# A change to a kernel

A Trainium2 kernel in raw Bass. Each change is traced through the code before it is run; then its result is given, and at the end why.

## The inputs

From the reference program:

~~~python
kernel_name = 'mk_seq_postln_d1_jaxref_r4_96e495'
~~~

The reference program's inputs, by name, type and shape:

~~~text
L0_attn_hidden_states: float32 [8, 512, 256]
L0_attn_w_qkv: float32 [1024, 256]
L0_attn_w_gated: float32 [512, 256]
L0_attn_w_proj: float32 [256, 512]
L0_attn_decay: float32 [8]
L0_ffn_gate_w: float32 [8, 256]
L0_ffn_fc1_w: float32 [8, 1024, 256]
L0_ffn_fc1_b: float32 [8, 1, 1024]
L0_ffn_fc2_w: float32 [8, 1024, 256]
L0_ffn_fc2_b: float32 [8, 1, 256]
~~~

## The kernel

This version passes the check below. Parts that the changes do not touch are left out, as marked.

~~~python
from contextlib import ExitStack
import numpy as np
import concourse.bass as bass
from concourse import mybir
from concourse.alu_op_type import AluOpType as ALU
F32 = mybir.dt.float32
F32R = mybir.dt.float32r
BF16 = mybir.dt.bfloat16
I32 = mybir.dt.int32
U32 = mybir.dt.uint32
ACT = mybir.ActivationFunctionType
AX = mybir.AxisListType.X
P = 128
B, T, D = 8, 512, 256
NH, DK, DV = 8, 32, 64
VD = NH * DV
NC = T // P
N = B * T
TILES = N // P
KD = D // P
E, H, TOPK = 8, 1024, 2
CAP = TOPK * N // E
SLOTS = E * CAP
HB = H // P
UT = 512
UM = UT // P
UNITS = SLOTS // UT
EPS = 1e-5
SKIP = 65536.0
LASTLAG = 3
def need(eng, sem, value):
    if not isinstance(value, int) or value > 0:
        eng.wait_ge(sem, value)
def hold(eng, sem, value, held):
    if not isinstance(value, int) or value > 0:
        eng.wait_ge(sem, value)
        eng.sem_inc(held, 1)
class Chunk:
    def __init__(self, b, c, lag=0):
        self.c = (c - lag) % NC
        self.b = b + (c - lag) // NC
        self.n = self.b * NC + self.c
        self.live = not isinstance(self.n, int) or 0 <= self.n < TILES
        self.par = self.c % 2
    def uses(self):
        return self.b * (NC // 2) + self.c // 2
def steps(eng, step):
    for b in range(2):
        for c in range(NC):
            step(b, c)
    with eng.Fori(2, B - 1) as b:
        for c in range(NC):
            step(b, c)
    for c in range(NC):
# ... lines 55 to 61 stand in the diff
        def sem(name):
            return top.enter_context(nc.semaphore(name))
        def sb(name, shape, dt=F32, ctx=top):
            return ctx.enter_context(nc.sbuf_tensor(name, shape, dt))
        decay_rows = dram("decay_rows", [NH, 512])
        x1_rows = dram("x1_rows", [N, D])
        acc_rows = dram("acc_rows", [N + CAP, D])
        slot_ids = dram("slot_ids", [TOPK * SLOTS, 2])
        count = sb("count", [P, TOPK * E])
        const = sb("const", [P, consts.shape[1]])
        landing = sb("landing", [P, KD * H + HB * D])
        w1_raw = landing[:, 0:KD * H].rearrange("p (k n) -> p k n", k=KD)
        w2_raw = landing[:, KD * H:].rearrange("p (k n) -> p k n", k=HB)
        expert_in = sem("expert_in")
        act_held, dve_held, pool_held = (sem(f"{x}_held") for x in ("act", "dve", "pool"))
        ident = const[:, 0:128]
        iota8 = const[:, 256:272].rearrange("p (j e) -> p j e", e=E)
        sign2 = const[:, 272:274]
        off2 = const[:, 274:276]
        token0 = const[:, 276:284].rearrange("p (c j) -> p c j", j=2)
        slot_no = const[:, 284:348].rearrange("p (e k) -> p e k", e=E)
# ... lines 83 to 89 stand in the diff
    ident, iota8, sign2, off2, token0 = (v[k] for k in ("ident", "iota8", "sign2", "off2", "token0"))
    before = const[:, 128:256]
    with ExitStack() as ctx:
        def sb(name, shape, dt=F32):
            return ctx.enter_context(nc.sbuf_tensor(name, shape, dt))
        def psum(name, shape):
            return ctx.enter_context(nc.psum_tensor(name, shape, F32))
        W3 = 2 * D + 2 * VD
        w_hi, w_lo = (sb(f"w_{x}", [P, KD, W3], F32R) for x in ("hi", "lo"))
        wp_hi, wp_lo = (sb(f"wp_{x}", [P, VD // P, D + E], F32R) for x in ("hi", "lo"))
        w_raw = raw[:, 0:KD * W3].rearrange("p (k n) -> p k n", k=KD)
        wp_raw = raw[:, KD * W3:KD * W3 + VD * 2].rearrange("p (k n) -> p k n", n=D)
        gw = sb("gw", [P, KD, E])
        gw_mid = sb("gw_mid", [P, KD, E])
        gx_hi, gx_lo = (sb(f"gx_{x}", [P, KD, E], F32R) for x in ("hi", "lo"))
        mean_of = sb("mean_of", [P, P])
        cos_t = sb("cos_t", [P, NC, 2 * D])
        sin_t = sb("sin_t", [P, NC, 2 * D])
        drow = sb("drow", [NH, 512])
        dpow = sb("dpow", [NH, 8])
        fade = sb("fade", [P, NH, P])
        fade_q = sb("fade_q", [P, 2, P])
        fade_k = fade[:, :, P - 1:P]
        fade_c = fade_q[:, :, P - 1]
        vmean = sb("vmean", [P, KD, NH])
        half_neg = sb("half_neg", [P, NH])
        before_b = sb("before_b", [P, P], BF16)
        ones_b = sb("ones_b", [P, P], BF16)
        token = sb("token", [P, NC, TOPK, 2])
        blank = sb("blank", [P, 2 * P])
        xt_raw = sb("xt_raw", [P, NC, KD, P])
        xt_hi, xt_lo = (sb(f"xt_{x}", [P, NC, KD, P], F32R) for x in ("hi", "lo"))
        x_tok = sb("x_tok", [P, NC, D])
        rot_a = sb("rot_a", [P, 2 * D])
        rot_b = sb("rot_b", [P, 2 * D])
        qk = sb("qk", [P, 2, 2 * D])
        k_fade = sb("k_fade", [P, 2, D])
        qk_t = sb("qk_t", [P, 2, 4, P])
        q_fade = sb("q_fade", [P, 2, 2, P])
        v_pad = sb("v_pad", [P, 2, NH, P])
        probs = sb("probs", [P, 2, NH, P])
        gate = sb("gate", [P, 2, VD])
        state = sb("state", [P, 2, 2, 4 * DV])
        state_c = sb("state_c", [P, 2, 2, DV])
        square = sb("square", [P, VD])
        ssum = sb("ssum", [P, 2, NH])
        svar = sb("svar", [P, NH])
        srstd = sb("srstd", [P, 2, NH])
        normed = sb("normed", [P, VD])
        gated = sb("gated", [P, 2, VD])
        gt_hi, gt_lo = (sb(f"gt_{x}", [P, VD // P, P], F32R) for x in ("hi", "lo"))
        z = sb("z", [P, 2, D])
        zstat = sb("zstat", [P, 2, 6])
        zmean = sb("zmean", [P, 2, 2])
        zvar = sb("zvar", [P, 1])
        zrstd = sb("zrstd", [P, 2, 1])
        zshift = sb("zshift", [P, 2, 1])
        x1 = sb("x1", [P, 2, D])
        best = sb("best", [P, 8])
        besti = sb("besti", [P, 8], U32)
        limit = sb("limit", [P, TOPK * E])
        hot = sb("hot", [P, 2, TOPK * E], BF16)
        place = sb("place", [P, TOPK * E])
        over = sb("over", [P, TOPK * E])
        slot_f = sb("slot_f", [P, 2])
        slot = sb("slot", [P, 2, 2], I32)
        ps_qk = psum("ps_qk", [P, 512])
        ps_t = psum("ps_t", [P, 512])
        ps_mix = psum("ps_mix", [P, 2048])
        ps_g, ps_v = ps_mix[:, 1024:1536], ps_mix[:, 1536:2048]
# ... lines 160 to 169 stand in the diff
        spread_set setup_step qk_sum kfade_done svar_done srstd_done zvar_done zrstd_done zshift_done state_c_done
        slot_done token_set spare_set""".split()
        s = {k: sem(k) for k in names}
        w_in, w_hi_done, w_lo_done = ([sem(f"{x}{j}") for j in range(4)] for x in ("w_in", "w_hi_done", "w_lo_done"))
        rope_in = [sem(f"rope_in{c}") for c in range(NC)]
        xt_in = [sem(f"xt_in{c}") for c in range(NC)]
        xk_in = [sem(f"xk_in{c}") for c in range(NC)]
        x1_saved = [sem(f"x1_saved{c}") for c in range(2)]
        ids_sent = [sem(f"ids_sent{c}") for c in range(NC)]
        col = [slice(512 * j, 512 * j + 512) for j in range(3)]
        parts = [(w_raw[:, :, c], w_hi[:, :, c], w_lo[:, :, c]) for c in col]
        parts.append((wp_raw, wp_hi[:, :, 0:D], wp_lo[:, :, 0:D]))
        wp_rows = probs[:, 1, :, :].rearrange("p h t -> p (h t)").rearrange("p (k n) -> p k n", k=KD)
        block = ctx.enter_context(nc.Block())
        @block.sync
        def _(sp):
            def load_columns(m):
                need(sp, s["xlo_done"], m.n - NC + 1)
                sp.dma_start(xt_raw[:, m.c], xT[:, :, bass.ds(m.n * P, P)]).then_inc(xt_in[m.c], 16)
            def load_rows(m):
                need(sp, s["z_done"], m.n - NC + 1)
                sp.dma_start(x_tok[:, m.c, :], xk[bass.ds(m.n * P, P), :]).then_inc(xk_in[m.c], 16)
            def load_rope(c):
                for t, row in ((cos_t, 0), (sin_t, 1)):
                    sp.dma_start(t[:, c, :], rope[row][:, c, :]).then_inc(rope_in[c], 16)
            sp.dma_start(dpow[:, 0:1], decay).then_inc(s["decay_in"], 16)
            load_columns(Chunk(0, 0))
            for j in (0, 1, 2):
                sp.dma_start(w_raw[:, :, col[j]], wT[:, :, col[j]]).then_inc(w_in[j], 16)
            sp.dma_start(const[:, :], consts).then_inc(s["const_in"], 16)
            sp.dma_start(gw[:, :, :], gwT).then_inc(s["gw_in"], 16)
            load_rope(0)
# ... lines 202 to 208 stand in the diff
            sp.dma_start(probs[:, 0], bass.AP(rows, 257, [[1, P], [512, NH], [1, P]])).then_inc(s["fades_in"], 16)
            for j in range(4):
                sp.dma_start(fade_q[DK * j:DK * j + DK, :, :],
                             bass.AP(rows, 512 * j + 128, [[0, DK], [2048, 2], [1, P]])).then_inc(s["fades_in"], 16)
            for c in range(2, NC):
                load_columns(Chunk(0, c))
            for c in range(1, NC):
                load_rope(c)
            for c in range(NC):
                load_rows(Chunk(0, c))
            sp.wait_ge(s["zero_set"], 2)
            for j in range(TOPK):
                half = slot_ids[j * SLOTS:(j + 1) * SLOTS, :].rearrange("(p c) o -> p (c o)", p=P)
                sp.dma_start(half, blank[:, 0:SLOTS * 2 // P]).then_inc(s["ids_set"], 16)
            for j in range(0, CAP, P):
                sp.dma_start(acc_rows[N + j:N + j + P, :], blank[:, :]).then_inc(s["spare_set"], 16)
            def step(b, c):
                m = Chunk(b + 1, c)
                if m.live and Chunk(b, c).live:
                    load_columns(m)
                m = Chunk(b, c, 2)
                if m.live:
                    sp.wait_ge(s["x1_done"], m.n + 1)
                    sp.dma_start(acc_rows[bass.ds(m.n * P, P), :], x1[:, m.par, :]).then_inc(x1_saved[m.par], 16)
                    sp.dma_start(x1_rows[bass.ds(m.n * P, P), :], x1[:, m.par, :]).then_inc(x1_saved[m.par], 16)
                    m = Chunk(m.b + 1, m.c)
                    if m.live:
                        load_rows(m)
# ... lines 237 to 242 stand in the diff
            for k in range(2):
                sp.wait_ge(x1_saved[k], 32 * TILES // 2)
            sp.wait_ge(v["expert_in"], 32)
            sp.wait_ge(s["spare_set"], 16 * CAP // P)
        @block.scalar
        def _(act):
            def split_x(m):
                act.wait_ge(xt_in[m.c], (m.b + 1) * 16)
                need(act, s["y_done"], m.n - NC + 1)
                act.activation(xt_hi[:, m.c], xt_raw[:, m.c], ACT.Copy).then_inc(s["xhi_done"], 1)
            def split_weights(j):
# ... lines 254 to 259 stand in the diff
            act.wait_ge(s["centred"], 1)
            split_weights(1)
            split_x(Chunk(0, 1))
            act.wait_ge(s["small_set"], 3)
            def step(b, c):
                m = Chunk(b, c, 3)
                if m.live:
                    act.wait_ge(s["zshift_done"], m.n + 1)
                    need(act, x1_saved[m.par], m.uses() * 32)
                    act.activation(x1[:, m.par, :], z[:, m.par, :], ACT.Identity, bias=zshift[:, m.par, :],
                                   scale=zrstd[:, m.par, :]).then_inc(s["x1_done"], 1)
                m = Chunk(b, c, 1)
                if m.live:
                    act.wait_ge(s["o_done"], m.n + 1)
                    need(act, s["ssum_done"], m.n)
                    act.activation(square[:, :], ps_o[:, :], ACT.Square, scale=DV ** -0.5).then_inc(s["square_done"], 1)
                m = Chunk(b, c)
                if m.live:
                    act.wait_ge(s["g_done"], m.n + 1)
                    need(act, s["gated_done"], m.n - 1)
                    act.activation(gate[:, m.par, :], ps_g, ACT.Silu).then_inc(s["gate_done"], 1)
                    act.wait_ge(s["v_done"], m.n + 1)
                    need(act, s["o_done"], m.n - 1)
                    vv = v_pad[:, m.par].rearrange("p (a two) (f c) -> p a (two f) c", two=2, c=DV)
                    act.activation(vv[:, :, ::3, :], ps_v.rearrange("p (a f c) -> p a f c", f=2, c=DV), ACT.Copy)\
                       .then_inc(s["v_out"], 1)
                    act.wait_ge(s["t_done"], m.n + 1)
                    need(act, s["s_done"], m.n - 1)
                    need(act, s["qfade_done"], m.b * (NC - 1) + max(m.c - 2, 0))
                    act.activation(qk_t[:, m.par].rearrange("p i t -> p (i t)"), ps_t[:, :], ACT.Copy)\
                       .then_inc(s["t_out"], 1)
                    if isinstance(m.n, int) and m.n == 0:
                        split_x(Chunk(0, 2))
                        split_x(Chunk(0, 3))
# ... lines 294 to 302 stand in the diff
                    need(act, s["y_done"], m.n)
                    act.activation(gt_hi[:, :, :].rearrange("p k t -> p (k t)"), ps_t[:, :], ACT.Copy)\
                       .then_inc(s["ghi_done"], 1)
                m = Chunk(b + 1, c, 2)
                if m.live and Chunk(b, c, 2).live:
                    split_x(m)
                m = Chunk(b, c)
                if m.live and m.c < NC - 1:
                    act.wait_ge(s["state_c_done"], m.b * (NC - 1) + m.c + 1)
                    need(act, s["o_done"], m.n)
                    for j in range(4):
# ... lines 314 to 319 stand in the diff
            def weights_ready(m, j):
                if isinstance(m.n, int) and m.n == 0:
                    pe.wait_ge(w_hi_done[j], 1)
                    pe.wait_ge(w_lo_done[j], 1)
            def three(out_, a_hi, a_lo, b_hi, b_lo, last, first=True):
                pe.matmul(out_, a_hi, b_hi, start=first, stop=False, skip_group_check=True)
                pe.matmul(out_, a_hi, b_lo, start=False, stop=False, skip_group_check=True)
                return pe.matmul(out_, a_lo, b_hi, start=False, stop=last, skip_group_check=True)
            def project(out_, m, col):
                for k in range(KD):
# ... lines 330 to 338 stand in the diff
                    weights_ready(m0, 0)
                    project(ps_qk[:, :], m0, 0).then_inc(s["qk_done"], 1)
                if m1.live:
                    need(pe, s["normed_done"], m1.n)
                    need(pe, s["state_c_done"], m1.b * (NC - 1) + min(m1.c + 1, NC - 1))
                    pe.wait_ge(s["probs_done"], m1.n + 1)
                    pe.wait_ge(s["v_out"], m1.n + 1)
                    for h in range(NH):
                        pair = h // 2
                        o = pe.matmul(ps_o[:, P * pair:P * pair + P], probs[:, m1.par, h, :], v_pad[:, m1.par, h, :],
                                      start=h == 0, stop=(m1.c == 0 and h == NH - 1), skip_group_check=True)
                    if m1.c > 0:
                        pe.wait_ge(s["qfade_done"], m1.b * (NC - 1) + m1.c)
                        pe.wait_ge(s["state_done"], m1.b * (NC - 1) + m1.c)
                        for g in range(2):
                            o = pe.matmul(ps_o[:, 256 * g:256 * g + 256], q_fade[:, m1.par, g, :], state[:, m1.par, g, :],
                                          start=False, stop=g == 1, skip_group_check=True)
                    o.then_inc(s["o_done"], 1)
                if m0.live:
                    need(pe, s["gate_done"], m0.n)
                    need(pe, s["probs_done"], m0.n)
                    weights_ready(m0, 2)
                    project(ps_g, m0, 2 * D + VD).then_inc(s["g_done"], 1)
                if m0.live:
                    need(pe, s["v_out"], m0.n)
                    weights_ready(m0, 1)
                    if isinstance(m0.n, int) and m0.n == 0:
                        for k in ("const_in", "gw_in"):
                            pe.wait_ge(s[k], 16)
                        pe.wait_ge(s["small_set"], 3)
                        pe.wait_ge(s["fixed"], 1)
                        for k in range(KD):
                            o = pe.matmul(ps_y[:, 480:480 + E], mean_of[:, :], gw[:, k, :], start=k == 0, stop=k == KD - 1)
                        o.then_inc(s["gm_done"], 1)
                    project(ps_v, m0, 2 * D).then_inc(s["v_done"], 1)
                    pe.wait_ge(s["qk_sum"], m0.n + 1)
                    need(pe, s["glo_done"], m0.n - 1)
                    need(pe, s["t_out"], m0.n)
                    for i in range(4):
                        o = pe.transpose(ps_t[:, P * i:P * i + P], qk[:, m0.par, P * i:P * i + P], ident)
                    o.then_inc(s["t_done"], 1)
                if m3.live:
                    pe.wait_ge(s["hot_done"], m3.n + 1)
                    if m0.live:
                        pe.wait_ge(s["rotated"], 2 * m0.n + 2)
                    else:
                        pe.wait_ge(s["count_done"], m3.n)
                    pe.matmul(ps_qk[:, 0:16], before_b[:, :], hot[:, m3.par, :], start=True, stop=True)
                    pe.matmul(ps_qk[:, 16:32], ones_b[:, :], hot[:, m3.par, :], start=True, stop=True).then_inc(s["c_done"], 1)
                if m2.live:
                    pe.wait_ge(s["glo_done"], m2.n + 1)
                    need(pe, s["z_done"], m2.n)
                    need(pe, s["besti_done"], m2.n)
                    weights_ready(m2, 3)
                    if isinstance(m2.n, int) and m2.n == 0:
                        pe.wait_ge(s["mixed_hi"], 2)
                        pe.wait_ge(s["mixed_lo"], 2)
                    for k in range(VD // P):
                        three(ps_y[:, 0:D + E], gt_hi[:, k, :], gt_lo[:, k, :], wp_hi[:, k, :], wp_lo[:, k, :],
                              False, k == 0)
                    for k in range(KD):
# ... lines 400 to 405 stand in the diff
                    pe.wait_ge(s["gate_done"], m0.n + 1)
                    for g in range(2):
                        for j in range(4):
                            r = slice(DK * j, DK * j + DK)
                            o = pe.matmul(ps_s[:, j, P * g:P * g + P], qk_t[r, m0.par, 2 + g, :], qk_t[r, m0.par, g, :],
                                          start=True, stop=True)
                    o.then_inc(s["s_done"], 1)
                if m0.live and m0.c < NC - 1:
                    pe.wait_ge(s["kfade_done"], m0.b * (NC - 1) + m0.c + 1)
                    if m1.live:
                        pe.wait_ge(s["normed_done"], m1.n + 1)
                    for g in range(2):
                        for j in range(4):
                            h = 4 * g + j
                            o = pe.matmul(ps_o[DK * j:DK * j + DK, DV * g:DV * g + DV],
                                          k_fade[:, m0.par, DK * h:DK * h + DK],
# ... lines 422 to 434 stand in the diff
                        pe.wait_ge(s["t_out"], m0.n + 1)
                    for i in range(4):
                        o = pe.transpose(ps_t[:, P * i:P * i + P], gated[:, m1.par, P * i:P * i + P], ident)
                    o.then_inc(s["n_done"], 1)
            steps(pe, step)
        @block.vector
        def _(dve):
            def split_x(m):
                dve.wait_ge(s["xhi_done"], m.n + 1)
                dve.tensor_tensor(xt_lo[:, m.c], xt_raw[:, m.c], xt_hi[:, m.c].bitcast(F32), ALU.subtract)\
                   .then_inc(s["xlo_done"], 1)
            passed = [0]
            def chain(instruction):
                instruction.then_inc(s["setup_step"], 1)
                passed[0] += 1
                dve.wait_ge(s["setup_step"], passed[0])
            chain(dve.memset(drow[:, :], 0.0))
            chain(dve.memset(drow[:, 127:128], 1.0))
            dve.wait_ge(s["decay_in"], 16)
            for i in range(7):
                chain(dve.tensor_tensor(dpow[:, i + 1:i + 2], dpow[:, i:i + 1], dpow[:, i:i + 1], ALU.mult))
            for i in range(7):
                w = 1 << i
                chain(dve.tensor_scalar(drow[:, 127 + w:127 + 2 * w], drow[:, 127:127 + w], dpow[:, i:i + 1],
                                             None, ALU.mult))
            chain(dve.tensor_copy(drow[:, 255:256], dpow[:, 7:8]))
            dve.tensor_copy(drow[:, 256:512], drow[:, 0:256][:, ::-1]).then_inc(s["drow_ready"], 1)
            dve.memset(mean_of[:, :], 1.0 / D).then_inc(s["small_set"], 1)
            dve.memset(ones_b[:, :], 1.0)
            def split_weights(j):
                raw, high, low = parts[j]
                dve.wait_ge(w_hi_done[j], 1)
                dve.tensor_tensor(low, raw, high.bitcast(F32), ALU.subtract).then_inc(w_lo_done[j], 1)
            split_x(Chunk(0, 0))
            split_weights(0)
            dve.wait_ge(w_in[1], 16)
            wv = [w_raw[:, k, 2 * D:2 * D + VD].rearrange("p (h c) -> p h c", h=NH) for k in range(KD)]
            for k in range(KD):
                chain(dve.tensor_reduce(vmean[:, k, :], wv[k], AX, ALU.add))
            chain(dve.tensor_scalar(vmean[:, :, :], vmean[:, :, :], 1.0 / DV, None, ALU.mult))
            for k in range(KD):
                o = dve.tensor_tensor(wv[k], wv[k], vmean[:, k, :].unsqueeze(2).to_broadcast([P, NH, DV]), ALU.subtract)
            o.then_inc(s["centred"], 1)
            dve.wait_ge(s["const_in"], 16)
            dve.tensor_copy(before_b[:, :], before).then_inc(s["fixed"], 1)
            chain(dve.tensor_scalar(count[:, 0:E], iota8[:, 0, :], float(CAP), None, ALU.mult))
            chain(dve.tensor_scalar(count[:, E:2 * E], iota8[:, 1, :], -float(CAP), -float(SLOTS + CAP - 1), ALU.mult,
                                    ALU.add))
            chain(dve.tensor_scalar(limit[:, :], count[:, :], float(CAP), None, ALU.add))
            dve.wait_ge(s["centred"], 1)
            split_weights(1)
            dve.wait_ge(s["small_set"], 3)
            def step(b, c):
                m0, m1, m2, m3 = (Chunk(b, c, lag) for lag in range(4))
                if m2.live:
                    dve.wait_ge(s["ghi_done"], m2.n + 1)
                    dve.tensor_tensor(gt_lo[:, :, :].rearrange("p k t -> p (k t)"), ps_t[:, :],
                                      gt_hi[:, :, :].bitcast(F32).rearrange("p k t -> p (k t)"), ALU.subtract)\
                       .then_inc(s["glo_done"], 1)
                if m0.live:
                    dve.wait_ge(s["qk_done"], m0.n + 1)
                    need(dve, s["qk_sum"], m0.n)
                    if isinstance(b, int) and b == 0:
                        dve.wait_ge(rope_in[m0.c], 32)
                    dve.tensor_tensor(rot_a[:, :], ps_qk[:, :], cos_t[:, m0.c, :], ALU.mult).then_inc(s["rotated"], 1)
                    pairs = [t.rearrange("p (f two) -> p f two", two=2)
                             for t in (rot_b[:, :], ps_qk[:, :], sin_t[:, m0.c, :])]
                    dve.tensor_tensor(pairs[0], pairs[1][:, :, ::-1], pairs[2], ALU.mult).then_inc(s["rotated"], 1)
                if isinstance(m0.n, int) and m0.n == 0:
                    split_x(Chunk(0, 1))
                    dve.wait_ge(s["fades_in"], 16 * 5)
                    dve.tensor_copy(fade[:, :, :], probs[:, 0, :, ::-1]).then_inc(s["fade_set"], 1)
                    dve.wait_ge(s["fade_set"], 1)
                    dve.wait_ge(s["gm_done"], 1)
                    dve.tensor_tensor(gw_mid[:, :, :], gw[:, :, :], ps_y[:, 480:480 + E].unsqueeze(1).to_broadcast([P, KD, E]),
                                      ALU.subtract).then_inc(s["gw_centred"], 1)
                if isinstance(m0.n, int) and m0.n == 1:
# ... lines 512 to 522 stand in the diff
                    dve.tensor_reduce(ssum[:, m1.par, :], square[:, :].rearrange("p (h c) -> p h c", h=NH), AX, ALU.add)\
                       .then_inc(s["ssum_done"], 1)
                if m1.live:
                    dve.wait_ge(s["srstd_done"], m1.n + 1)
                    need(dve, s["gated_done"], m1.n)
                    dve.tensor_tensor(normed[:, :].rearrange("p (h c) -> p h c", h=NH),
                                      ps_o[:, :].rearrange("p (h c) -> p h c", h=NH),
                                      srstd[:, m1.par, :].unsqueeze(2).to_broadcast([P, NH, DV]), ALU.mult)\
                       .then_inc(s["normed_done"], 1)
                    dve.wait_ge(s["normed_done"], m1.n + 1)
                    dve.wait_ge(s["gate_done"], m1.n + 1)
                    need(dve, s["n_done"], m1.n - 1)
                    dve.tensor_tensor(gated[:, m1.par, :], normed[:, :], gate[:, m1.par, :], ALU.mult)\
                       .then_inc(s["gated_done"], 1)
                if m3.live:
                    dve.wait_ge(s["c_done"], m3.n + 1)
                    need(dve, s["count_done"], m3.n)
                    dve.tensor_tensor(place[:, :], ps_qk[:, 0:16], count[:, :], ALU.add).then_inc(s["place_sum"], 1)
                    dve.wait_ge(s["place_sum"], m3.n + 1)
                    dve.tensor_tensor(count[:, :], ps_qk[:, 16:32], count[:, :], ALU.add).then_inc(s["count_done"], 1)
                if m2.live:
                    dve.wait_ge(s["y_done"], m2.n + 1)
                    dve.wait_ge(xk_in[m2.c], (m2.b + 1) * 16)
                    need(dve, s["x1_done"], m2.n - 1)
                    dve.tensor_tensor(z[:, m2.par, :], ps_y[:, 0:D], x_tok[:, m2.c, :], ALU.add)\
                       .then_inc(s["z_done"], 1)
                    dve.wait_ge(s["z_done"], m2.n + 1)
                    dve.bn_stats(zstat[:, m2.par, :], z[:, m2.par, :]).then_inc(s["zstat_done"], 1)
                    hold(dve, s["zstat_done"], m2.n + 1, v["dve_held"])
                    dve.bn_aggr(zmean[:, m2.par, :], zstat[:, m2.par, :]).then_inc(s["zmean_done"], 1)
                if m0.live:
                    dve.wait_ge(s["s_done"], m0.n + 1)
                    need(dve, s["o_done"], m0.n - 1)
                    by_row = [a.rearrange("p (g j) t -> p j g t", g=2) for a in (probs[:, m0.par], fade[:, :, :])]
                    dve.tensor_tensor(by_row[0], ps_s[:, :, 0:2 * P].rearrange("p j (g t) -> p j g t", g=2), by_row[1],
                                      ALU.mult).then_inc(s["probs_done"], 1)
                if m0.live and m0.c < NC - 1:
                    dve.wait_ge(s["u_done"], m0.b * (NC - 1) + m0.c + 1)
# ... lines 561 to 570 left out
                if m2.live:
                    dve.max(best[:, :], ps_y[:, D:D + E]).then_inc(s["best_done"], 1)
# ... lines 573 to 577 left out
                    dve.max_index(besti[:, :], best[:, :], ps_y[:, D:D + E]).then_inc(s["besti_done"], 1)
# ... lines 579 to 583 left out
                    need(dve, s["c_done"], m2.n - 1)
# ... lines 585 to 603 left out
        def _(pool):
# ... lines 605 to 608 left out
            pool.wait_ge(s["const_in"], 16)
# ... lines 610 to 616 left out
            def split_x(m):
                pool.wait_ge(s["xhi_done"], m.n + 1)
                pool.tensor_tensor(xt_lo[:, m.c], xt_raw[:, m.c], xt_hi[:, m.c].bitcast(F32), ALU.subtract)\
                    .then_inc(s["xlo_done"], 1)
            def rotated_sum(m):
                need(pool, s["t_done"], m.n - 1)
# ... lines 623 to 632 left out
            rotated_sum(Chunk(0, 0))
            def step(b, c):
                m0, m1, m2, m3 = (Chunk(b, c, lag) for lag in range(4))
# ... lines 636 to 642 left out
                if m0.live and m0.c < NC - 1:
                    if isinstance(m0.n, int) and m0.n == 0:
                        pool.wait_ge(s["fade_set"], 1)
                    need(pool, s["u_done"], m0.b * (NC - 1) + max(m0.c - 1, 0))
# ... lines 647 to 658 left out
                if m0.live and m0.c > 0:
                    pool.wait_ge(s["t_out"], m0.n + 1)
                    need(pool, s["o_done"], m0.n - 1)
                    pool.tensor_tensor(q_fade[:, m0.par], qk_t[:, m0.par, 0:2, :], fade_q[:, :, :], ALU.mult)\
                        .then_inc(s["qfade_done"], 1)
                if m3.live and Chunk(b + 1, c, 3).live:
                    split_x(Chunk(b + 1, c, 3))
                if isinstance(m0.n, int) and m0.n == 0:
                    split_weights(3)
                    pool.wait_ge(s["zero_set"], 3)
                    pool.wait_ge(s["ids_set"], 16 * TOPK)
                if Chunk(b, c, 4).live:
                    scatter_ids(Chunk(b, c, 4))
# ... lines 672 to 675 left out
                if Chunk(b, c, -1).live:
                    rotated_sum(Chunk(b, c, -1))
            steps(pool, step)
            scatter_ids(Chunk(B - 1, NC - 1))
            for k in range(NC):
                pool.wait_ge(ids_sent[k], 32 * B)
def phase_two(nc, sem, v):
    w1T, b1, w2, b2, out = (v[k] for k in ("w1T", "b1", "w2", "b2", "out"))
    x1_rows, slot_ids, acc_rows, count = (v[k] for k in ("x1_rows", "slot_ids", "acc_rows", "count"))
    w1_raw, w2_raw, expert_in = (v[k] for k in ("w1_raw", "w2_raw", "expert_in"))
    ident, slot_no, iota8 = (v[k] for k in ("ident", "slot_no", "iota8"))
# ... lines 687 to 694 left out
    with ExitStack() as ctx:
# ... lines 696 to 769 left out
        def _(sp):
            sp.dma_start(ids[:, :], slot_ids.rearrange("(c p) o -> c (p o)", p=P)).then_inc(s["ids_in"], 16)
            sp.dma_start(b1_all[:, :, :], b1).then_inc(s["bias_in"], 16)
            sp.dma_start(b2_all[:, :, :], bass.AP(b2.tensor, 0, [[0, P], [D, E], [1, D]])).then_inc(s["bias_in"], 16)
            with sp.Fori(1, E) as e:
                sp.wait_ge(s["wlo_done"], e * HB)
                sp.dma_start(w1_raw, w1T[bass.ds(e, 1)].rearrange("a p k n -> (a p) k n")).then_inc(expert_in, 16)
                sp.dma_start(w2_raw, w2[bass.ds(e, 1)].rearrange("a p k n -> (a p) k n")).then_inc(expert_in, 16)
# ... lines 778 to 789 left out
        def _(act):
            def weights(e, par, piece):
# ... lines 792 to 794 left out
                act.activation(w1_hi[:, par, :, c], w1_raw[:, :, c], ACT.Copy)
                act.activation(w2_hi[:, par, piece, :], w2_raw[:, piece, :], ACT.Copy).then_inc(s["whi_done"], 1)
            def turned(u, par):
                need(act, s["fc1_done"], (u - 1) * HB)
                for k in range(KD):
                    act.wait_ge(s["turned"], KD * u + k + 1)
                    act.activation(xg_hi[:, par, k, :], ps_x[:, UT * k:UT * k + UT], ACT.Copy).then_inc(s["xhi"], 1)
            def relu(e, u, k):
# ... lines 803 to 805 left out
                late = isinstance(u, int) and u >= EARLY
# ... lines 807 to 850 left out
        def _(pe):
# ... lines 852 to 855 left out
            def turn(u, par, nth):
                pe.wait_ge(gathered[par], 16 * UM * nth)
                need(pe, s["xlo"], KD * u)
                for k in range(KD):
                    for m in range(UM):
                        o = pe.transpose(ps_x[:, UT * k + P * m:UT * k + P * m + P], rows_in[:, par, m, P * k:P * k + P],
                                         ident)
# ... lines 863 to 889 left out
            for o in range(2):
                t = pe.transpose(ps_h[0][:, P * o:P * o + P], pairs_in[:, o, :], ident)
# ... lines 892 to 908 left out
        def _(dve):
# ... lines 910 to 920 left out
            def split(u, k):
                g = u * HB + k
                dve.wait_ge(s["relu_done"], g + 1)
                if not (isinstance(u, int) and u >= EARLY):
# ... lines 925 to 1134 left out
def _tables():
    f = np.float32
    pos = np.arange(T, dtype=f)
    freq = f(1) / (10000.0 ** (np.arange(D // 2) / (D // 2))).astype(f)
    phase = (pos[:, None] * freq[None, :]).astype(np.float64)
    width = ((np.arange(0, D, 2) + 0.4 * D) / (1.4 * D)).astype(f).astype(np.float64)
    grow = width[None, :] ** (pos[:, None].astype(np.float64) / 512.0)
    rope = np.zeros((2, T, 2, D), np.float64)
    for i, scale in enumerate((grow * DK ** -0.5, 1.0 / grow)):
        rope[0, :, i, :] = np.repeat(np.cos(phase) * scale, 2, axis=1)
        rope[1, :, i, 0::2] = -np.sin(phase) * scale
        rope[1, :, i, 1::2] = np.sin(phase) * scale
    rope = rope.reshape(2, NC, P, 2 * D).transpose(0, 2, 1, 3).astype(f)
    p = np.arange(P)
    token = [[[j * N + c * P - T for j in range(TOPK)] for c in range(NC)]]
    parts = [
        np.eye(P),
        (p[:, None] < p[None, :]),
        np.tile(np.arange(E), (P, TOPK)),
        np.tile([1, -1], (P, 1)),
        np.tile([0, SLOTS + CAP - 1], (P, 1)),
        (np.array(token) + p[:, None, None]).reshape(P, NC * TOPK),
        np.tile(np.arange(CAP // P) * P, (P, E)) + p[:, None],
    ]
    return np.ascontiguousarray(rope), np.concatenate(parts, axis=1).astype(f)
def kernel(**inputs):
    import numpy as _np
    import concourse.bacc as _bacc
    from concourse import mybir as _mybir
    from concourse.bass_utils import run_bass_kernel_spmd as _run
    x, w_qkv, w_gated, w_proj, decay, gate_w, w1, b1, w2, b2 = (
        _np.asarray(inputs[k]) for k in (
            "L0_attn_hidden_states", "L0_attn_w_qkv", "L0_attn_w_gated", "L0_attn_w_proj", "L0_attn_decay",
            "L0_ffn_gate_w", "L0_ffn_fc1_w", "L0_ffn_fc1_b", "L0_ffn_fc2_w", "L0_ffn_fc2_b"))
    rows = x.reshape(N, D)
    rope, consts = _tables()
    arrays = {
        "xT": rows.T.reshape(KD, P, N).transpose(1, 0, 2),
# ... lines 1173 to 1179 stand in the diff
        "b1": b1.reshape(E, HB, P).transpose(2, 0, 1),
        "w2": w2.reshape(E, HB, P, D).transpose(0, 2, 1, 3),
        "b2": b2.reshape(E, D),
        "rope": rope,
        "consts": consts,
    }
    arrays = {f"in_{k}": _np.ascontiguousarray(a) for k, a in arrays.items()}
    nc = _bacc.Bacc("TRN2", target_bir_lowering=False, num_devices=1)
    args = [nc.dram_tensor(k, a.shape, _mybir.dt.from_np(a.dtype), kind="ExternalInput").ap() for k, a in arrays.items()]
    args.append(nc.dram_tensor("out_0", (N, D), F32, kind="ExternalOutput").ap())
    moe_layer(nc, *args)
    r = _run(nc, [arrays], core_ids=[0])
    return r.results[0]["out_0"].reshape(B, T, D)
~~~

## The check

Each version is built for the chip and then run in the instruction-level simulator with its race detector on. The run must end, and the outputs must be finite and agree with the reference within bounds. A version can fail by a data race, a semaphore race, a deadlock, NaN or inf, wrong values, a read of memory that it has not written, or a refusal by the build. The simulator fills memory that was never written with NaN and refuses most reads of bytes that still belong to an earlier tile.

## Change 1, to the kernel above

~~~diff
--- before.py
+++ after.py
@@ -55,7 +55,7 @@
         step(B - 1, c)
     for c in range(LASTLAG):
         step(B, c)
-def moe_layer(nc, xT, xk, wT, wpT, wp, decay, gwT, w1T, b1, w2, b2, rope, consts, out):
+def moe_layer(nc, xT, xk, wT, wpT, decay, gwT, w1T, b1, w2, b2, rope, consts, out):
     with ExitStack() as top:
         def dram(name, shape, dt=F32):
             return nc.dram_tensor(name, shape, dt, kind="Internal").ap()
@@ -83,7 +83,7 @@
         phase_one(nc, sem, locals())
         phase_two(nc, sem, locals())
 def phase_one(nc, sem, v):
-    xT, xk, wT, wpT, wp, decay, gwT = (v[k] for k in ("xT", "xk", "wT", "wpT", "wp", "decay", "gwT"))
+    xT, xk, wT, wpT, decay, gwT = (v[k] for k in ("xT", "xk", "wT", "wpT", "decay", "gwT"))
     rope, consts = v["rope"], v["consts"]
     decay_rows, x1_rows, slot_ids, acc_rows = (v[k] for k in ("decay_rows", "x1_rows", "slot_ids", "acc_rows"))
     count, const, raw = (v[k] for k in ("count", "const", "landing"))
@@ -160,10 +160,10 @@
         ps_s = ps_mix[:, :].rearrange("p (j c) -> p j c", j=4)
         ps_o = psum("ps_o", [P, 512])
         ps_y = psum("ps_y", [P, 512])
-        names = """const_in decay_in wp_in drow_out fades_in fade_set gw_in ids_set
+        names = """const_in decay_in drow_out fades_in fade_set gw_in ids_set
         centred drow_ready fixed small_set zero_set
-        qk_done v_done g_done t_done s_done o_done u_done n_done y_done c_done gm_done gp_done
-        xhi_done v_out gate_done t_out square_done ghi_done mixed_hi
+        qk_done v_done g_done t_done s_done o_done u_done n_done y_done c_done gm_done gp_done wpt_done
+        xhi_done v_out gate_done t_out square_done ghi_done mixed_hi wpt_out
         xlo_done rotated qfade_done probs_done state_done ssum_done normed_done gated_done glo_done z_done
         zstat_done zmean_done x1_done best_done gw_centred mixed_lo besti_done hot_done place_sum over_set place_over place_mul
         place_done count_done
@@ -202,7 +202,6 @@
             sp.wait_ge(s["drow_ready"], 1)
             sp.dma_start(decay_rows, drow[:, :]).then_inc(s["drow_out"], 16)
             sp.dma_start(wp_raw, wpT).then_inc(w_in[3], 16)
-            sp.dma_start(wp_rows, wp).then_inc(s["wp_in"], 16)
             load_columns(Chunk(0, 1))
             sp.wait_ge(s["drow_out"], 16)
             rows = decay_rows.tensor
@@ -237,6 +236,7 @@
                 if isinstance(b, int) and b == 1 and c == 0:
                     for j in range(4):
                         sp.wait_ge(w_lo_done[j], 1)
+                    sp.wait_ge(s["gp_done"], 1)
                     sp.dma_start(v["w1_raw"], v["w1T"][0]).then_inc(v["expert_in"], 16)
                     sp.dma_start(v["w2_raw"], v["w2"][0]).then_inc(v["expert_in"], 16)
             steps(sp, step)
@@ -254,6 +254,9 @@
                 act.wait_ge(w_in[j], 16)
                 raw, high, _ = parts[j]
                 act.activation(high, raw, ACT.Copy).then_inc(w_hi_done[j], 1)
+            def proj_out(k):
+                act.wait_ge(s["wpt_done"], k + 1)
+                act.activation(wp_rows[:, k, :], ps_y[:, :], ACT.Copy).then_inc(s["wpt_out"], 1)
             split_x(Chunk(0, 0))
             split_weights(0)
             split_weights(2)
@@ -294,9 +297,9 @@
                         split_weights(3)
                         act.wait_ge(s["gw_centred"], 1)
                         act.activation(gx_hi[:, :, :], gw_mid[:, :, :], ACT.Copy).then_inc(s["mixed_hi"], 1)
-                        act.wait_ge(s["gp_done"], 1)
-                        act.activation(wp_hi[:, :, D:D + E], ps_y[:, 0:4 * E].rearrange("p (k e) -> p k e", e=E), ACT.Copy)\
-                           .then_inc(s["mixed_hi"], 1)
+                        proj_out(0)
+                    if isinstance(m.n, int) and m.n == 1:
+                        proj_out(1)
                 m = Chunk(b, c, 1)
                 if m.live:
                     act.wait_ge(s["n_done"], m.n + 1)
@@ -314,6 +317,10 @@
                         r = slice(DK * j, DK * j + DK)
                         o = act.activation(state[r, 1 - m.par, :, DV * j:DV * j + DV], state_c[r, 1 - m.par, :, :], ACT.Copy)
                     o.then_inc(s["state_done"], 1)
+                if isinstance(m.n, int) and m.n == 1:
+                    act.wait_ge(s["gp_done"], 1)
+                    act.activation(wp_hi[:, :, D:D + E], ps_y[:, 0:4 * E].rearrange("p (k e) -> p k e", e=E), ACT.Copy)\
+                       .then_inc(s["mixed_hi"], 1)
             steps(act, step)
         @block.tensor
         def _(pe):
@@ -330,9 +337,17 @@
                     o = three(out_, xt_hi[:, m.c, k, :], xt_lo[:, m.c, k, :], w_hi[:, k, col:col + 512],
                               w_lo[:, k, col:col + 512], k == KD - 1, k == 0)
                 return o
+            def turn_proj(k):
+                pe.wait_ge(w_in[3], 16)
+                for i in range(VD // P):
+                    o = pe.transpose(ps_y[:, P * i:P * i + P], wp_raw[:, i, P * k:P * k + P], ident)
+                o.then_inc(s["wpt_done"], 1)
             def step(b, c):
                 m0, m1, m2, m3 = (Chunk(b, c, lag) for lag in range(4))
                 if m0.live:
+                    if isinstance(m0.n, int) and m0.n == 1:
+                        pe.wait_ge(s["wpt_out"], 1)
+                        turn_proj(1)
                     pe.wait_ge(s["xlo_done"], m0.n + 1)
                     need(pe, s["rotated"], 2 * m0.n)
                     need(pe, s["count_done"], m0.n - 3)
@@ -400,6 +415,13 @@
                         o = three(ps_y[:, D:D + E], xt_hi[:, m2.c, k, :], xt_lo[:, m2.c, k, :], gx_hi[:, k, :],
                                   gx_lo[:, k, :], k == KD - 1, False)
                     o.then_inc(s["y_done"], 1)
+                if isinstance(m0.n, int) and m0.n == 1:
+                    pe.wait_ge(s["wpt_out"], 2)
+                    for i in range(VD // P):
+                        for k in range(KD):
+                            o = pe.matmul(ps_y[:, E * i:E * i + E], wp_rows[:, k, P * i:P * i + P], gw_mid[:, k, :],
+                                          start=k == 0, stop=k == KD - 1)
+                    o.then_inc(s["gp_done"], 1)
                 if m0.live:
                     pe.wait_ge(s["t_out"], m0.n + 1)
                     pe.wait_ge(s["v_out"], m0.n + 1)
@@ -422,13 +444,8 @@
                                           v_pad[:, m0.par, h, DV * (h % 2):DV * (h % 2) + DV], start=True, stop=True)
                     o.then_inc(s["u_done"], 1)
                 if isinstance(m0.n, int) and m0.n == 0:
-                    pe.wait_ge(s["wp_in"], 16)
                     pe.wait_ge(s["gw_centred"], 1)
-                    for i in range(VD // P):
-                        for k in range(KD):
-                            o = pe.matmul(ps_y[:, E * i:E * i + E], wp_rows[:, k, P * i:P * i + P], gw_mid[:, k, :],
-                                          start=k == 0, stop=k == KD - 1)
-                    o.then_inc(s["gp_done"], 1)
+                    turn_proj(0)
                 if m1.live:
                     pe.wait_ge(s["gated_done"], m1.n + 1)
                     if m0.live:
@@ -512,11 +529,12 @@
                     dve.wait_ge(s["mixed_hi"], 1)
                     dve.tensor_tensor(gx_lo[:, :, :], gw_mid[:, :, :], gx_hi[:, :, :].bitcast(F32), ALU.subtract)\
                        .then_inc(s["mixed_lo"], 1)
+                    split_x(Chunk(0, 2))
+                    split_x(Chunk(0, 3))
+                if isinstance(m0.n, int) and m0.n == 2:
                     dve.wait_ge(s["mixed_hi"], 2)
                     dve.tensor_tensor(wp_lo[:, :, D:D + E], ps_y[:, 0:4 * E].rearrange("p (k e) -> p k e", e=E),
                                       wp_hi[:, :, D:D + E].bitcast(F32), ALU.subtract).then_inc(s["mixed_lo"], 1)
-                    split_x(Chunk(0, 2))
-                    split_x(Chunk(0, 3))
                 if m1.live:
                     dve.wait_ge(s["square_done"], m1.n + 1)
                     need(dve, s["svar_done"], m1.n - 1)
@@ -1173,7 +1191,6 @@
         "xk": rows,
         "wT": _np.concatenate([w_qkv, w_gated], axis=0).T.reshape(KD, P, -1).transpose(1, 0, 2),
         "wpT": w_proj.T.reshape(VD // P, P, D).transpose(1, 0, 2),
-        "wp": w_proj.reshape(KD, P, VD).transpose(1, 0, 2),
         "decay": decay.reshape(NH, 1),
         "gwT": gate_w.T.reshape(KD, P, E).transpose(1, 0, 2),
         "w1T": w1.transpose(0, 2, 1).reshape(E, KD, P, H).transpose(0, 2, 1, 3),
~~~

### Trace

1. Hunks in order.
- `moe_layer` signature, the `phase_one` unpack and the host dictionary each lose `wp`.
- `names`: `wp_in` goes; `wpt_done` and `wpt_out` come.
- SP: the DMA into `wp_rows` goes; `gp_done` is awaited before expert 0's loads into `landing`.
- ACT: `proj_out(k)` copies `ps_y` to `wp_rows[:, k, :]`, for k=0 at chunk 0 and k=1 at chunk 1. The `wp_hi[:, :, D:D + E]` write moves to the end of step 1.
- PE: `turn_proj(k)` does four transposes of `wp_raw` into `ps_y`, for k=0 at the end of step 0 and k=1 at the start of step 1. The `gp_done` matmuls move into step 1, before the `s_done` block.
- DVE: the `wp_lo[:, :, D:D + E]` subtraction moves from step 1 to step 2; the two `split_x` calls stay in step 1.

2. Arguments. The dictionary order is now xT, xk, wT, wpT, decay, gwT, then w1T onward. The signature reads `xT, xk, wT, wpT, decay, gwT, w1T, ...`. They line up. Both printed uses of `wp_in` (SP increment, PE wait) are removed with the name. The net gain is one semaphore; about a hundred are named in this phase.

3. Values. `wpT` holds `w_proj[n, 128*i + p]` at `[p, i, n]`. The transpose of `wp_raw[:, i, P*k:P*k+P]` puts `w_proj[128k + r, 128i + q]` at partition r, column 128i+q of `ps_y`. The removed input was `w_proj.reshape(KD, P, VD).transpose(1, 0, 2)`, so `[r, k, v] = w_proj[128k + r, v]`. `wp_rows` is the 1024-element `probs[:, 1]` seen as 2 x 512, so one `ps_y` bank of 512 fp32 fills one k exactly. The contents match.

4. Operand legality. `wp_raw` is a view of `landing`, F32, and `ident` is F32, 128 x 128. Input and output are both fp32, and the output is PSUM. ACT reads PSUM and writes fp32 SBUF. Four 128-column outputs stay inside the 2 KiB bank. Nothing is illegal here.

5. First reads. Does PE read `ident` or `wp_raw` too early? In step 0 PE waits `const_in` before the `gm_done` matmuls, and `turn_proj` has `pe.wait_ge(w_in[3], 16)`, the full increment of the single DMA into `wp_raw`. `gw_mid` is covered by `gw_centred`, awaited just before `turn_proj(0)`. In step 1 `wp_rows` is covered by `pe.wait_ge(s["wpt_out"], 2)`, which only two ACT copies can reach. All are written first.

6. Bank `ps_y`, in sequence:
- PE writes columns 480..487 and increments `gm_done`; DVE reads them and raises `gw_centred`.
- PE waits `gw_centred`, transposes k=0, and `wpt_done`=1. ACT reads, and `wpt_out`=1.
- In step 1 PE waits `wpt_out` 1, transposes k=1, and `wpt_done`=2. ACT waits 2 and reads, and `wpt_out`=2.
- PE waits 2, writes columns 0..31, and `gp_done`=1.
- ACT waits `gp_done`, reads, and `mixed_hi`=2. DVE waits `mixed_hi` 2 in step 2, reads, and `mixed_lo`=2.
- PE's first y group (m2.n=0, step 2) waits `mixed_hi` 2 and `mixed_lo` 2.

Could two engines touch the bank together? Every handover has a wait on an instruction's completion, so no pair is open.

7. Accumulation bits. The Trainium skill's PSUM page says that a `first_mm` matmul clears the bits of the whole bank on the quadrants it writes, not the data. The gm group closed at k=1 and DVE had read it. Each gp pair runs k=0 with start, then k=1, before the next i begins, so one pair's clear never cuts into another's open sum. The finished earlier columns keep their data.

8. `probs[:, 1]` now holds `wp_rows` until step 1. DVE's first write there is at m0.n=1, after `dve.wait_ge(s["s_done"], m0.n + 1)`, value 2. The second `s_done` increment sits on a PE matmul issued after the gp matmuls. The Trainium skill's TensorE page states that MATMULs start and complete in program order, so the gp reads are finished, and ACT's writes precede them through `wpt_out`. The fade DMA uses `probs[:, 0]` only. No overlap is left.

9. `wp_raw` lifetime. Previously PE did not read it; now expert 0's DMA could overwrite it. The second `turn_proj` runs in step 1, and `gp_done` comes from a later PE matmul. SP has `sp.wait_ge(s["gp_done"], 1)` before both expert loads at b=1, c=0. The split's readers stay covered by `w_lo_done[3]`. Closed by that added line.

10. Deadlock, step 0. ACT's `proj_out(0)` waits `wpt_done` 1, set at the end of PE step 0. That PE work needs t_out, v_out, gate_done, kfade_done and gw_centred. ACT's three are earlier than `proj_out(0)` in its own stream, and DVE's `gw_centred` needs `gm_done`, issued before v. ACT formerly waited `gp_done` at this point in its stream, produced at the same PE point. No cycle.

11. Deadlock, step 1. PE waits `wpt_out` 1, given by ACT in step 0 with nothing from PE step 1 required. PE then issues qk, o, g, v and t, and stops at `wpt_out` 2. ACT reaches `proj_out(1)` after `square` (o_done 1), g_done 2, v_done 2 and t_done 2, all earlier PE work. `t_done` 2 needs `qk_sum` 2, hence DVE's step 1 rotations, which come before any DVE wait on PE's later blocks. Does DVE still wait in step 1 for `mixed_hi` 2? No: only value 1, from ACT step 0, remains there; the second wait is now in step 2. DVE's probs wait on `s_done` 2 follows gp, and nothing before gp needs probs 2.

12. ACT's tail of step 1 waits n_done 1, state_c_done 2 and then gp_done 1. `n_done` 1 needs gated_done 1 from DVE and t_out 2, already given. `state_c_done` comes from DVE after u_done 2, which PE issues without this tail. In step 2 DVE does `glo` and both rotations, then waits `mixed_hi` 2 from this tail. The tail needs nothing from step 2, so it finishes.

13. Scope of the special branches. They test `isinstance(m.n, int)` and `m.n` (`m0.n` on PE and DVE) against 0, 1 or 2, true only in step(0, 0), step(0, 1) or step(0, 2). In ACT's final block `m` is again `Chunk(b, c)`. Inside the runtime loop `n` is no integer, so a middle trip adds nothing; in the unrolled last batch (up to n=31) `n` is an integer but not 0, 1 or 2, so it adds nothing either. `xlo_done` reaches 4 on DVE in step 1 as before, so PE's wait of 3 in step 2 is met.

14. Weighing. The hidden DVE and Pool lines cannot be checked, but every printed access closes. The riskiest new access is PE's late read of `wp_raw` in `landing`, closed by SP's `gp_done` wait; next is ACT's write into `probs[:, 1]`, closed by `s_done` 2. The forecast is that the version runs to the end with the same values.

Verdict before the run: it passes the check (chance of passing: 93 in 100).

### Result

The version passed the check. It also gave the right result on a Trainium2 chip.

## Why change 1 passed

A near version failed with a data race:

~~~text
RaceCondition: Single-core race (core 0)
WRITE(probs) without proper synchronization with prior op READ(probs) which is PE instruction #95, but this WRITE is only synchronized with PE instructions through #86.
Prior Instruction I-925 :  PE Matmult wait:S[wpt_out]>=2 out=[dt.float32@ps_y_set:[[512, 128], [1, 8]]] in=[dt.float32@gw_mid_set:[[16, 128], [1, 8]], dt.float32@probs_set+1024:[[2048, 128], [1, 128]]] start_tensor_calc=True stop_tensor_calc=False tile_size=(128, 128) tile_position=(0, 0) 
[cut]
~~~

From that version to this one:

~~~diff
--- before.py
+++ after.py
@@ -416,4 +416,11 @@
                                   gx_lo[:, k, :], k == KD - 1, False)
                     o.then_inc(s["y_done"], 1)
+                if isinstance(m0.n, int) and m0.n == 1:
+                    pe.wait_ge(s["wpt_out"], 2)
+                    for i in range(VD // P):
+                        for k in range(KD):
+                            o = pe.matmul(ps_y[:, E * i:E * i + E], wp_rows[:, k, P * i:P * i + P], gw_mid[:, k, :],
+                                          start=k == 0, stop=k == KD - 1)
+                    o.then_inc(s["gp_done"], 1)
                 if m0.live:
                     pe.wait_ge(s["t_out"], m0.n + 1)
@@ -440,11 +447,4 @@
                     pe.wait_ge(s["gw_centred"], 1)
                     turn_proj(0)
-                if isinstance(m0.n, int) and m0.n == 1:
-                    pe.wait_ge(s["wpt_out"], 2)
-                    for i in range(VD // P):
-                        for k in range(KD):
-                            o = pe.matmul(ps_y[:, E * i:E * i + E], wp_rows[:, k, P * i:P * i + P], gw_mid[:, k, :],
-                                          start=k == 0, stop=k == KD - 1)
-                    o.then_inc(s["gp_done"], 1)
                 if m1.live:
                     pe.wait_ge(s["gated_done"], m1.n + 1)
@@ -530,10 +530,10 @@
                     dve.tensor_tensor(gx_lo[:, :, :], gw_mid[:, :, :], gx_hi[:, :, :].bitcast(F32), ALU.subtract)\
                        .then_inc(s["mixed_lo"], 1)
+                    split_x(Chunk(0, 2))
+                    split_x(Chunk(0, 3))
                 if isinstance(m0.n, int) and m0.n == 2:
                     dve.wait_ge(s["mixed_hi"], 2)
                     dve.tensor_tensor(wp_lo[:, :, D:D + E], ps_y[:, 0:4 * E].rearrange("p (k e) -> p k e", e=E),
                                       wp_hi[:, :, D:D + E].bitcast(F32), ALU.subtract).then_inc(s["mixed_lo"], 1)
-                    split_x(Chunk(0, 2))
-                    split_x(Chunk(0, 3))
                 if m1.live:
                     dve.wait_ge(s["square_done"], m1.n + 1)
~~~

The easiest thing to break was the reuse of `probs[:, 1]`. `wp_rows` is a view of it, filled by ACT in `proj_out` and read by the `gp_done` matmuls on PE. DVE's first product into the same bytes comes at m0.n = 1, after `dve.wait_ge(s["s_done"], m0.n + 1)`, a wait for 2. That product does not wait on `gp_done`. It is safe only because the second `s_done` increment sits on a matmul issued after the gp matmuls. The Trainium skill's TensorE page states that MATMULs start and complete in program order, so `s_done` 2 also covers the gp reads.

The near version issued the gp block after `turn_proj(0)`, behind the `s_done` and `u_done` blocks. There `s_done` 2 said nothing about the gp reads. The message shows exactly that: PE instruction #95, a Matmult waiting for `wpt_out`>=2 and reading `probs_set+1024`, against a `WRITE(probs)` synchronized with PE only through #86. Element 1024 in a row of 2048 is the start of `probs[:, 1]`. The message does not print the writer, but a count of PE matmuls and transposes names it. Step 0 issues 44, and step 1 of the near version then issues 4 for `turn_proj(1)`, 6 for qk, 8 for o, 6 for g, 6 for v, 4 transposes and 8 for s. So #86 is the last s matmul, which carries `s_done` 2; the u block is the next 8, and #95 is the first gp matmul. The write to `probs` that waits for `s_done` 2 is DVE's `probs_done` product at m0.n = 1.

The deciding rule is the PE completion order from the skill page, applied to the order of the blocks in the code.

The other hunk, on DVE, moves `split_x(Chunk(0, 2))` and `split_x(Chunk(0, 3))` from step 2 to step 1 and does not touch `probs`. By the code it mends a second fault that the message does not report: in step 2 those calls stood behind rotations that wait for `qk_done` 3, which PE gives only after `xlo_done` 3, which those calls give.

The trace in hindsight. The forecast was right. Step 8 decided it: it found the aliasing of `wp_rows` with `probs[:, 1]` and closed it with `s_done` 2 and the PE completion order, which is the ordering the near version lacked. Step 13 checked the other difference, that `xlo_done` reaches 4 in step 1. Recounted, `probs[:, 1]` is 8 x 128 = 1024 elements, seen as 2 x 512; `xlo_done` does reach 4 in step 1; the net gain is one semaphore. Steps 11 and 12 lean partly on left-out Pool and DVE lines, for `qk_sum` and `state_c_done`; the completed run settles that those waits are met in the simulator, and the chip run also gave the right result.

To carry over. When a change parks data in a buffer that a later step overwrites, and a compute instruction reads it, find the semaphore the overwriter waits on and check that its increment sits on the last borrowed read, on a later compute instruction or explicit drain of the reader's engine, or behind such a drain or a wait for such an increment. On PE, matmul completion order then carries the cover.
